# A change to a kernel

A Trainium2 kernel in raw Bass. Each change is traced through the code before it is run; then its result is given, and at the end why.

## The inputs

The reference program's inputs, by name, type and shape:

~~~text
x: float32 [16, 128, 128]
ctx_1024: float32 [16, 128, 128]
fside_Bx16xSxS2_0: float32 [16, 16, 128, 128]
L0_xattn_Wq: float32 [128, 128]
L0_xattn_bq: float32 [128]
L0_xattn_Wk: float32 [128, 128]
L0_xattn_bk: float32 [128]
L0_xattn_Wv: float32 [128, 128]
L0_xattn_bv: float32 [128]
L0_xattn_Wo: float32 [128, 128]
L0_xattn_bo: float32 [128]
L0_ffn_ln1_g: float32 [128]
L0_ffn_ln1_b: float32 [128]
L0_ffn_ln2_g: float32 [128]
L0_ffn_ln2_b: float32 [128]
L0_ffn_wq: float32 [128, 128]
L0_ffn_bq: float32 [128]
L0_ffn_wk: float32 [128, 128]
L0_ffn_bk: float32 [128]
L0_ffn_wv: float32 [128, 128]
L0_ffn_bv: float32 [128]
L0_ffn_wo: float32 [128, 128]
L0_ffn_bo: float32 [128]
L0_ffn_gate_w: float32 [128, 8]
L0_ffn_gate_b: float32 [8]
L0_ffn_w1: float32 [8, 128, 512]
L0_ffn_b1: float32 [8, 512]
L0_ffn_w2: float32 [8, 512, 128]
L0_ffn_b2: float32 [8, 128]
~~~

## The kernel

This version passes the check below. Parts that the changes do not touch are left out, as marked.

~~~python
import numpy as np
from contextlib import ExitStack
import concourse.bass as bass
from concourse import mybir
B, S, D = 16, 128, 128
NH, HD = 16, 8
E, F = 8, 512
FC = F // 128
EPS = 1e-5
SCALE = HD ** -0.5
G = 4
NG = NH // G
PAIR = 2 * S
NPAIR = B // 2
UNROLL = 4
NT = 3
ROWS = NT * NT * HD
KROWS = 96
VC = 32
MASKED = -1e30
TR = D // HD
TQ = S // TR
TILE = 128
NTILES = B * S // TILE + E - 1
TBUF = 4
WIDTH = 2 * D + 1
SELF, CROSS, FFN = 0, 1, 2
PERM_M = NG + 1
def wait(eng, sem, value, apart=None):
    if not isinstance(value, int) or value > 0:
        eng.wait_ge(sem, value)
        if apart is not None and not isinstance(value, int):
            eng.sem_inc(apart, 1)
class Step:
    def __init__(self, eng, layer, t):
        fixed = isinstance(t, int)
        snap = (lambda v: v) if fixed else eng.snap
        self.layer, self.t = layer, t
        self.first = snap(t * UNROLL)
        self.groups = snap(t * (UNROLL * NG))
        self.maxes = snap(t * (UNROLL * PERM_M))
    def batch(self, k):
        return self.first + (B * self.layer + k)
    def group(self, k, g):
        return self.groups + (B * NG * self.layer + k * NG + g)
    def maxuse(self, k, g):
        return self.maxes + (B * PERM_M * (self.layer - 1) + k * PERM_M + g)
    def pair(self, j):
        return self.t * 2 + (NPAIR * self.layer + j)
    def turn(self, j):
        return self.t + (NPAIR // 2 * self.layer + j // 2)
def build(nc, a, out):
    f32, bf16, i32 = mybir.dt.float32, mybir.dt.bfloat16, mybir.dt.int32
    ALU, ACT, AX = mybir.AluOpType, mybir.ActivationFunctionType, mybir.AxisListType
    ctx = ExitStack()
    with ctx:
        def sb(name, shape, dt=f32):
            return ctx.enter_context(nc.sbuf_tensor(name, shape, dt))
        def sem(name):
            return ctx.enter_context(nc.semaphore(name))
# ... lines 61 to 111 left out
        before = sb("before", [128, 128])
# ... lines 113 to 129 left out
        pb = ctx.enter_context(nc.psum_tensor("prep_bank", [128, 512], f32))
        fb = ctx.enter_context(nc.psum_tensor("finish_bank", [128, 512], f32))
        sbk = [ctx.enter_context(nc.psum_tensor(f"score_bank{i}", [128, G * S], f32)) for i in range(2)]
        mbk = [ctx.enter_context(nc.psum_tensor(f"max_bank{i}", [128, G * S], f32)) for i in range(2)]
        obk = [ctx.enter_context(nc.psum_tensor(f"out_bank{i}", [128, NG * S], f32)) for i in range(2)]
        scratch = nc.dram_tensor("parts_scratch", (2, 2, NT, HD, NH, PAIR), bf16, kind="Internal").ap()
        row_elems = NH * PAIR
        routed = nc.dram_tensor("routed_rows", (NTILES * TILE, WIDTH), f32, kind="Internal").ap()
        WRITES, READS = 2 * 16, (NT + 1) * 16
# ... lines 139 to 159 left out
        s_qk = sem("qk_ready")
        s_hi = sem("high_parts")
        s_r1 = sem("first_rest")
        s_mid = sem("middle_parts")
        s_lo = sem("low_parts")
        s_resbias = sem("residual_biased")
# ... lines 166 to 174 left out
        s_oevac = sem("out_copied")
        s_otr = sem("out_transposed")
        s_inv = sem("rowsum_inverted")
        s_invsel = sem("inverse_in_block")
# ... lines 179 to 205 left out
        P_CREDIT, PV_CREDIT, OEV_CREDIT, OTR_CREDIT, RES_CREDIT, MFREE_CREDIT = 2, 4, 2, 2, 1, 2
        SUM_CREDIT, COPY_CREDIT, HN2_CREDIT, MIDT_CREDIT, DN_CREDIT = 2, 2, 1, 1, 1
        block = ctx.enter_context(nc.Block())
        def steps(eng, layer, slot):
            def body(t, last):
                st = Step(eng, layer, t)
                for k in range(UNROLL):
                    slot(st, k, last)
            with eng.Fori(0, B // UNROLL - 1) as t:
                body(t, False)
            body(B // UNROLL - 1, True)
        def tile_slots(eng, slot):
            slot(0, 0)
            with eng.Fori(0, (NTILES - 3) // TBUF) as t:
                for k in range(1, TBUF + 1):
                    slot(eng.snap(t * TBUF + k), k)
            for s in range(NTILES - 2, NTILES + 1):
                slot(s, s)
        def due(s, k, ahead):
            return 0 <= s + ahead < NTILES if isinstance(s, int) else True
        @block.sync
        def _(sp):
# ... lines 228 to 239 left out
            sp.dma_start(gate_b[:], a["gate_b"].partition_broadcast(128)).then_inc(s_w, 16)
            def write_parts(layer, turn, i, pair_no):
                wait(sp, s_lo, pair_no + 1)
                wait(sp, s_stack[i], turn * READS)
                for w in range(1 if layer == SELF else 2):
                    sp.dma_start(scratch[i, w].rearrange("p d h k -> (d h) p k"),
                                 parts[:, i, :, w, :]).then_inc(s_wr[i], 16)
                if layer == SELF:
                    sp.sem_inc(s_wr[i], WRITES // 2)
            def read_stack(layer, turn, i, pair_no):
                wait(sp, s_wr[i], turn * WRITES + WRITES)
                wait(sp, s_e, pair_no * (2 * NG) - 2 * (2 * NG) + 2 * NG)
                wk = 0 if layer == SELF else 1
                for part in range(NT):
                    q_src = bass.AP(tensor=scratch.tensor, offset=scratch[i, 0, part].offset,
                                    ap=[[0, NT], [row_elems, HD], [1, row_elems]])
                    r0 = part * NT * HD
                    sp.dma_start(stack[r0:r0 + NT * HD, i, 0, :, :], q_src).then_inc(s_stack[i], 16)
                k_src = bass.AP(tensor=scratch.tensor, offset=scratch[i, wk].offset,
                                ap=[[0, NT], [row_elems, NT * HD], [1, row_elems]])
                sp.dma_start(stack[0:ROWS, i, 1, :, :], k_src).then_inc(s_stack[i], 16)
            def load_bias(n, batch_no, i, turn):
                wait(sp, s_e, (batch_no - 3) * NG)
                src = a["bias"][bass.ds(n, 1)].rearrange("o h q k -> q (o h) k")
                for half in range(2):
                    heads = slice(half * NH // 2, (half + 1) * NH // 2)
                    sp.dma_start(bias_in[:, i, heads, :], src[:, heads, :]).then_inc(s_bias[i], 16)
            def load_ctx(first, i, pair_no):
                wait(sp, s_t, pair_no - 1)
                sp.dma_start(ctx_in[:, i, :, :],
                             a["ctx"][bass.ds(first, 2)].rearrange("b s d -> s b d")).then_inc(s_ctx[i], 16)
            sp.wait_ge(s_dve_const, 1)
            for layer in (SELF, CROSS, FFN):
                z = Step(sp, layer, 0)
                if layer == CROSS:
# ... lines 275 to 278 left out
                if layer == SELF:
# ... lines 280 to 284 left out
                    sp.dma_start(routed.rearrange("(t p) w -> p t w", p=TILE),
                                 filler[:].unsqueeze(1).to_broadcast([128, NTILES, WIDTH])).then_inc(s_fill, 16)
                write_parts(layer, z.turn(0), 0, z.pair(0))
                read_stack(layer, z.turn(0), 0, z.pair(0))
                write_parts(layer, z.turn(1), 1, z.pair(1))
                def slot(st, k, last):
                    j = k // 2
                    if layer == CROSS and k % 2 == 0 and not last:
                        load_ctx(st.first + 2 * (j + 2), j, st.pair(j + 2))
                    if k % 2 == 0 and not (last and j == 1):
                        read_stack(layer, st.turn(j + 1), (j + 1) % 2, st.pair(j + 1))
                    if layer == CROSS and not (last and k >= 1):
                        load_bias(st.first + (k + 3), st.batch(k + 3), (k + 3) % 4, 0)
                    if k % 2 == 1 and not last:
                        write_parts(layer, st.turn(j + 2), j, st.pair(j + 2))
                steps(sp, layer, slot)
            sp.wait_ge(s_routed, 16 * B)
            def load_values(i, buf):
                wait(sp, s_xT, i + (1 - TBUF))
                sp.dma_start(tile_xn[:, buf, :], routed[bass.ds(i * TILE, TILE), 0:D]).then_inc(s_values[buf], 16)
            def load_residuals(i, buf):
                wait(sp, s_stored[buf], (i - buf) * (16 // TBUF))
                sp.dma_start(tile_res[:, buf, :], routed[bass.ds(i * TILE, TILE), D:WIDTH]).then_inc(s_residuals[buf], 16)
# ... lines 308 to 323 left out
        def _(pool):
# ... lines 325 to 357 left out
            def inverse_deviation(norm_no):
                wait(pool, s_mv, norm_no * 2 + 2, s_apart_pool)
                nc.gpsimd.tensor_scalar(vareps[:], meanvar[:, :, 1], EPS, None, ALU.add).then_inc(s_ve, 1)
                wait(pool, s_ve, norm_no + 1)
                nc.gpsimd.tensor_tensor(rstd[:], vareps[:], minus_half[:], ALU.pow).then_inc(s_rstd, 1)
            def norm_no(st, j):
                return st.pair(j) if st.layer < FFN else (st.t * 4 + (2 * NPAIR + 2 * j))
            def start_pair(st, j):
                inverse_deviation(norm_no(st, j))
                if st.layer == FFN:
                    inverse_deviation(norm_no(st, j) + 1)
                if st.layer != SELF:
                    wait(pool, s_xn, st.pair(j) * 2 + 2)
                    res = x_sb if st.layer == CROSS else y_sb
                    row = rows[:, 1 if st.layer == CROSS else 3, :]
                    for s in range(2):
                        r = res[:, st.first + (2 * j + s), :]
                        last = nc.gpsimd.tensor_tensor(r, r, row, ALU.add)
                    last.then_inc(s_resbias, 1)
            def low_parts(st, j):
                i = j % 2
                n = 1 if st.layer == SELF else 2
                wait(pool, s_mid, st.pair(j) + 1)
                nc.gpsimd.tensor_tensor(parts[:, i, 2, 0:n, :], rest[:, 0:n, :], parts[:, i, 1, 0:n, :],
                                        ALU.subtract).then_inc(s_lo, 1)
            def self_values(st, j):
                wait(pool, s_xn, st.pair(j) * 2 + 2)
                for s in range(2):
                    wait(pool, s_pv, (st.pair(j) * 2 - 2) * NG + PV_CREDIT, s_apart_pool)
                    nc.gpsimd.tensor_copy(vaug[:, (2 * j + s) % UNROLL, :, 0:HD],
                                          xn[:, j % 2, s, :].rearrange("p (d h) -> p h d", d=HD)).then_inc(s_v, 1)
            pool.wait_ge(s_dve_const, 2)
            for layer in (SELF, CROSS, FFN):
                z = Step(pool, layer, 0)
                start_pair(z, 0)
# ... lines 393 to 397 left out
                def slot(st, k, last):
                    j = k // 2
                    if k % 2 == 0 and not last:
                        start_pair(st, j + 2)
                    if k % 2 == 1:
                        if layer == SELF and not (last and j == 1):
                            self_values(st, j + 1)
                        if not last:
                            low_parts(st, j + 2)
                steps(pool, layer, slot)
# ... lines 408 to 422 left out
            def store_tile(i, buf):
                wait(pool, s_sum, i + (1 + SUM_CREDIT), s_apart_pool)
                nc.gpsimd.indirect_dma_start(
                    out=out.rearrange("b s d -> (b s) d"),
                    out_offset=bass.IndirectOffsetOnAxis(ap=tile_res[:, buf, :].bitcast(i32)[:, D:D + 1], axis=0),
                    in_=tile_res[:, buf, 0:D], in_offset=None,
                    bounds_check=B * S - 1, oob_is_err=False).then_inc(s_stored[buf], 16)
# ... lines 430 to 435 left out
        def _(pe):
            def mm(o, lhsT, rhs, start=True, stop=True, **kw):
                return nc.tensor.matmul(o, lhsT, rhs, start=start, stop=stop, **kw)
            def tr(o, src, stop=True):
                return nc.tensor.matmul(o, src, ident[:], start=True, stop=stop, is_transpose=True)
            def transposes(st, j):
                i = j % 2
                wait(pe, s_xn, st.pair(j) * 2 + 2)
                if st.layer == SELF:
                    wait(pe, s_r1, st.pair(j))
                elif st.layer == CROSS:
                    wait(pe, s_ctx[i], st.t * 16 + (j // 2 * 16 + 16))
                for s in range(2):
                    last = tr(pb[:, s * S:(s + 1) * S], xn[:, i, s, :])
                if st.layer == CROSS:
                    for s in range(2):
                        last = tr(pb[:, PAIR + s * S:PAIR + (s + 1) * S], ctx_in[:, i, s, :])
                last.then_inc(s_t, 1)
            def qk_products(st, j):
                i, key_side = j % 2, 1 if st.layer == CROSS else 0
                wq, wk = ("xq", "xk") if st.layer == CROSS else ("fq", "fk")
                wait(pe, s_hT, st.pair(j) + 1 - NPAIR)
                mm(pb[:, 0:PAIR], wx[wq][:], hT[:, i, 0, :])
                mm(pb[:, PAIR:2 * PAIR], wx[wk][:], hT[:, i, key_side, :]).then_inc(s_qkp, 1)
            def v_products(st, j):
                i, key_side = j % 2, 1 if st.layer == CROSS else 0
                wv = wx["xv" if st.layer == CROSS else "fv"]
                for s in range(2):
                    last = mm(pb[:, s * S:(s + 1) * S], hT[:, i, key_side, s * S:(s + 1) * S], wv[:])
                last.then_inc(s_vp, 1)
            def score_maxes(st, k, g):
                wait(pe, s_mfree, st.maxuse(k, g) + (1 - 2 + MFREE_CREDIT))
                if g == 0:
                    wait(pe, s_stack[k // 2 % 2], st.turn(k // 2) * READS + READS)
                i, s, bank = k // 2 % 2, k % 2, mbk[(k * PERM_M + g) % 2]
                for h in range(G):
                    last = mm(bank[:, h * S:(h + 1) * S],
                              stack[:, i, 0, g * G + h, s * S:(s + 1) * S], stack[:, i, 1, g * G + h, s * S:(s + 1) * S])
                last.then_inc(s_mp, 1)
            def max_transposed(st, k):
                wait(pe, s_mparts, st.batch(k) + (1 - B))
                wait(pe, s_mfree, st.maxuse(k, NG) + (1 - 2 + MFREE_CREDIT))
                bank = mbk[(k * PERM_M + NG) % 2]
                nc.tensor.transpose(bank[:].bitcast(bf16)[:, 0:128], maxparts[:], identb[:]).then_inc(s_mp, 1)
            def scores(st, k, g):
                i, s, bank = k // 2 % 2, k % 2, sbk[g % 2]
                wait(pe, s_p, st.group(k, g) + (1 - 2 + P_CREDIT))
                if g == 0:
                    wait(pe, s_stack[i], st.turn(k // 2) * READS + READS)
                    if st.layer == CROSS:
                        wait(pe, s_bias[k % 4], st.t * 32 + 32)
                    if st.layer != SELF:
                        wait(pe, s_mfree, st.maxuse(k, NG) + (1 + MFREE_CREDIT))
                for h in range(G):
                    o, head = bank[:, h * S:(h + 1) * S], g * G + h
                    q = stack[:, i, 0, head, s * S:(s + 1) * S]
                    key = stack[:, i, 1, head, s * S:(s + 1) * S]
                    if st.layer == SELF:
                        mm(o, identb[:], causal[:], stop=False)
                    elif st.layer == CROSS:
                        tr(o, bias_in[:, k % 4, head, :], stop=False)
                    last = mm(o, key, q, start=st.layer == FFN, stop=st.layer == SELF)
                    if st.layer != SELF:
                        last = mm(o, pick[:, head, :], maxT[:, k % 2, :], start=False)
                last.then_inc(s_e, 1)
            def add_outputs(st, k, g):
                wait(pe, s_p, st.group(k, g) + (1 + P_CREDIT))
                if g == 0:
                    wait(pe, s_v, st.batch(k) + (2 - k % 2))
                    wait(pe, s_oevac, st.batch(k) + (1 - 2 + OEV_CREDIT))
                for h in range(G):
                    last = mm(obk[k % 2][VC * h:VC * (h + 1), g * S:(g + 1) * S], vaug[:, k, g * G + h, :],
                              probs[:, g, h * S:(h + 1) * S], tile_position=(0, VC * h))
                last.then_inc(s_pv, 1)
            def out_transposed(st, k):
                wait(pe, s_oevac, st.batch(k) + (1 + OEV_CREDIT))
                wait(pe, s_res, st.batch(k) + (1 - 1 + RES_CREDIT))
                for g in range(NG):
                    last = tr(fb[:, g * S:(g + 1) * S], outT[:, k % 2, g * S:(g + 1) * S])
                last.then_inc(s_otr, 1)
            def attention_transposed(st, k):
                wait(pe, s_att, st.batch(k) + 1)
                tr(fb[:, 0:S], att[:]).then_inc(s_atr, 1)
            def out_projected(st, k):
                if st.layer == CROSS:
                    wait(pe, s_att, st.batch(k) + 1)
                    for d in range(HD):
                        last = mm(fb[:, 0:D], att_sel[:, d, :, :].rearrange("p h t -> p (h t)"), wxo[:, d, :],
                                  start=d == 0, stop=d == HD - 1)
                    last.then_inc(s_oproj, 1)
                else:
                    wait(pe, s_attT, st.batch(k) + (1 - 2 * B))
                    mm(fb[:, 0:D], attT[:], wx["fo"][:]).then_inc(s_oproj, 1)
            pe.sem_inc(s_pv, PV_CREDIT)
            pe.sem_inc(s_otr, OTR_CREDIT)
            pe.sem_inc(s_dn, DN_CREDIT)
            pe.wait_ge(s_pool_const, 12)
            pe.wait_ge(s_dve_const, 4)
            pe.wait_ge(s_w, 16 * 15)
            for layer in (SELF, CROSS, FFN):
                z = Step(pe, layer, 0)
                full = layer != SELF
                for j in range(2):
                    if layer == CROSS and j == 0:
                        pe.wait_ge(s_r1, NPAIR)
                    if layer == FFN and j == 0:
                        pe.wait_ge(s_v, 2 * B)
                    if full and j == 1:
                        wait(pe, s_v, z.batch(2))
                    transposes(z, j)
                    if full:
                        qk_products(z, j)
                        wait(pe, s_qk, z.pair(j) + 1 - NPAIR)
                    if full and j == 0:
                        v_products(z, 0)
                if full:
                    for g in range(NG):
                        score_maxes(z, 0, g)
                    max_transposed(z, 0)
                for g in range(NG // 2):
                    scores(z, 0, g)
                    if full:
                        score_maxes(z, 1, g)
                if full:
                    score_maxes(z, 1, 2)
                def slot(st, k, last):
                    j = k // 2
                    more = not (last and k >= UNROLL - 1)
                    more2 = not (last and k >= UNROLL - 2)
                    next_pair = k % 2 == 1 and not (last and j == 1)
                    pair_after = k % 2 == 0 and not last
                    add_outputs(st, k, 0)
                    if full and more:
                        score_maxes(st, k + 1, 3)
                    scores(st, k, 2)
                    add_outputs(st, k, 1)
                    scores(st, k, 3)
                    if full and more:
                        max_transposed(st, k + 1)
                    add_outputs(st, k, 2)
                    if more:
                        scores(st, k + 1, 0)
                    add_outputs(st, k, 3)
                    if pair_after:
                        if full:
                            wait(pe, s_v, st.batch(2 * (j + 1)))
                        transposes(st, j + 2)
                    if full and more2:
                        score_maxes(st, k + 2, 0)
                    out_transposed(st, k)
                    if more:
                        scores(st, k + 1, 1)
                    if full and more2:
                        score_maxes(st, k + 2, 1)
                    if full and pair_after:
                        qk_products(st, j + 2)
                    if full and next_pair:
                        wait(pe, s_qk, st.pair(j + (1 if last else 2)) + (1 - NPAIR))
                        v_products(st, j + 1)
                    if layer == FFN:
                        attention_transposed(st, k)
                    if full and more2:
                        score_maxes(st, k + 2, 2)
                    if full:
                        out_projected(st, k)
                steps(pe, layer, slot)
            pe.wait_ge(s_v, 3 * B)
            pe.wait_ge(s_res, 3 * B + RES_CREDIT)
            with pe.Fori(0, NPAIR // 2) as t:
                for i in range(2):
                    pe.wait_ge(s_xn, t * 4 + (3 * B + 2 + 2 * i))
                    pe.wait_ge(s_hn2, t * 2 + (i + HN2_CREDIT))
                    for s in range(2):
                        last = tr(pb[:, s * S:(s + 1) * S], xn[:, i, s, :])
                    last.then_inc(s_t, 1)
            pe.wait_ge(s_hn2, NPAIR + HN2_CREDIT)
            for n in range(B):
                last = mm(fb[:, n * E:(n + 1) * E], hn2T[:, n * S:(n + 1) * S], gate_w[:])
            last.then_inc(s_g, 1)
            pe.wait_ge(s_onehot, 1)
            mm(fb[:, 0:B * E], before[:], onehot[:].rearrange("p b e -> p (b e)"))
            mm(fb[:, B * E:2 * B * E], ones[:], onehot[:].rearrange("p b e -> p (b e)")).then_inc(s_rank, 1)
            def expert(i):
                return pe.value_load(tile_expert_i[0:1, i:i + 1] if isinstance(i, int)
                                     else tile_expert_i[0:1, bass.ds(i, 1)], min_val=0, max_val=E - 1)
            def tile_transposed(i, k):
                wait(pe, s_values[k % TBUF], (i - k % TBUF) * (16 // TBUF) + 16)
                wait(pe, s_tT, i - 1)
                tr((pb, fb)[k % 2][:, 0:S], tile_xn[:, k % TBUF, :]).then_inc(s_xT, 1)
            def hidden(i, k):
                e = expert(i)
                wait(pe, s_tT, i + 1)
                wait(pe, s_mid2, i - 1)
                mm(sbk[k % 2][:], hn2T_tile[:, k % 2, :], w1[:, bass.ds(e, 1), :].rearrange("p o f -> p (o f)")).then_inc(s_up, 1)
            def hidden_transposed(i, k):
                wait(pe, s_mid2, i + 1)
                wait(pe, s_midT, i + (1 - 2 + MIDT_CREDIT))
                for c in range(FC):
                    last = tr(mbk[k % 2][:, c * S:(c + 1) * S], mid[:, k % 2, c * 128:(c + 1) * 128])
                last.then_inc(s_midp, 1)
            def expert_output(i, k):
                e = expert(i)
                wait(pe, s_midT, i + (1 + MIDT_CREDIT))
                wait(pe, s_moe_out, i + (1 - 2 + SUM_CREDIT))
                for c in range(FC):
                    last = mm(obk[k % 2][:, 0:D], midT[:, k % 2, c * S:(c + 1) * S],
                              w2[:, bass.ds(e, 1), c, :].rearrange("p o d -> p (o d)"), start=c == 0, stop=c == FC - 1)
                last.then_inc(s_dn, 1)
            pe.wait_ge(s_moe, 64)
            pe.wait_ge(s_route, 1)
            tile_transposed(0, 0)
            tile_transposed(1, 1)
            hidden(0, 0)
            def expert_slot(s, k):
                if due(s, k, 1):
                    hidden(s + 1, k + 1)
                if due(s, k, 0):
                    hidden_transposed(s, k)
                if due(s, k, 2):
                    tile_transposed(s + 2, k + 2)
                if due(s, k, -1):
                    expert_output(s - 1, k - 1)
            tile_slots(pe, expert_slot)
        @block.scalar
        def _(act):
            def take_hT(st, j):
                i = j % 2
                wait(act, s_t, st.pair(j) + 1)
                wait(act, s_vp, st.pair(j) - NPAIR - 1)
                if st.layer == CROSS:
                    nc.scalar.copy(hT[:, i, :, :].rearrange("p a k -> p (a k)"), pb[:]).then_inc(s_hT, 1)
                else:
                    nc.scalar.activation(hT[:, i, 0, :], pb[:, 0:PAIR], ACT.Identity,
                                         bias=cols[:, 5:6], scale=cols[:, 4:5]).then_inc(s_hT, 1)
            def take_qk(st, j):
                wait(act, s_qkp, st.pair(j) + 1 - NPAIR)
                wait(act, s_r1, st.pair(j))
                if st.layer == CROSS:
                    nc.scalar.activation(qk[:, 0, :], pb[:, 0:PAIR], ACT.Identity, bias=xbq_scaled[:], scale=SCALE)
                    nc.scalar.activation(qk[:, 1, :], pb[:, PAIR:2 * PAIR], ACT.Identity,
                                         bias=cols[:, 1:2], scale=1.0).then_inc(s_qk, 1)
                else:
                    nc.scalar.activation(qk[:, 0, :], pb[:, 0:PAIR], ACT.Identity, bias=cols[:, 2:3], scale=1.0)
                    nc.scalar.activation(qk[:, 1, :], pb[:, PAIR:2 * PAIR], ACT.Identity,
                                         bias=cols[:, 3:4], scale=1.0).then_inc(s_qk, 1)
            def high_parts(st, j, writes):
                i = j % 2
                wait(act, s_wr[i], writes)
                if st.layer == SELF:
                    wait(act, s_t, st.pair(j) + 1)
                    nc.scalar.copy(parts[:, i, 0, 0, :], pb[:, 0:PAIR]).then_inc(s_hi, 1)
                else:
                    wait(act, s_qk, st.pair(j) + 1 - NPAIR)
                    nc.scalar.copy(parts[:, i, 0, :, :], qk[:]).then_inc(s_hi, 1)
            def middle_parts(st, j):
                i, n = j % 2, 1 if st.layer == SELF else 2
                wait(act, s_r1, st.pair(j) + 1)
                nc.scalar.copy(parts[:, i, 1, 0:n, :], rest[:, 0:n, :]).then_inc(s_mid, 1)
            def exponentials(st, k, g):
                wait(act, s_e, st.group(k, g) + 1)
                wait(act, s_pv, st.group(k, g) + (1 - 4 + PV_CREDIT))
                nc.scalar.activation(probs[:, g, :], sbk[g % 2][:], ACT.Exp,
                                     scale=1.0 if st.layer == CROSS else SCALE).then_inc(s_p, 1)
            def take_out(st, k):
                wait(act, s_pv, st.group(k, NG) + PV_CREDIT)
                wait(act, s_otr, st.batch(k) + (1 - 2 + OTR_CREDIT))
                nc.scalar.copy(outT[:, k % 2, :], obk[k % 2][:]).then_inc(s_oevac, 1)
            def take_attT(st, k):
                wait(act, s_atr, st.batch(k) + (1 - 2 * B))
                nc.scalar.copy(attT[:], fb[:, 0:S]).then_inc(s_attT, 1)
            act.sem_inc(s_p, P_CREDIT)
            act.sem_inc(s_oevac, OEV_CREDIT)
            act.sem_inc(s_copied, COPY_CREDIT)
            act.sem_inc(s_hn2, HN2_CREDIT)
            act.sem_inc(s_midT, MIDT_CREDIT)
            act.wait_ge(s_dve_const, 5)
            for layer in (SELF, CROSS, FFN):
                z = Step(act, layer, 0)
                full = layer != SELF
                for j in range(2):
                    if full:
                        take_hT(z, j)
                        take_qk(z, j)
                    high_parts(z, j, z.turn(j) * WRITES)
                    middle_parts(z, j)
                for g in range(NG // 2):
                    exponentials(z, 0, g)
                def slot(st, k, last):
                    j = k // 2
                    more = not (last and k >= UNROLL - 1)
                    pair_after = k % 2 == 0 and not last
                    parts_due = k % 2 == 1 and not last
                    exponentials(st, k, 2)
                    if parts_due and full:
                        take_qk(st, j + 2)
                    exponentials(st, k, 3)
                    if parts_due and full:
                        high_parts(st, j + 2, st.turn(j + 2) * WRITES)
                    if pair_after and not full:
                        high_parts(st, j + 2, st.turn(j + 2) * WRITES)
                    if more:
                        exponentials(st, k + 1, 0)
                    take_out(st, k)
                    if pair_after and full:
                        take_hT(st, j + 2)
                    if more:
                        exponentials(st, k + 1, 1)
                    if parts_due:
                        middle_parts(st, j + 2)
                    if layer == FFN:
                        take_attT(st, k)
                steps(act, layer, slot)
            act.wait_ge(s_e, 2 * B * NG)
            with act.Fori(0, NPAIR // 2) as t:
                for i in range(2):
                    n = act.snap(t * 2 + i)
                    act.wait_ge(s_xn, n * 2 + (3 * B + 2))
                    nc.scalar.copy(rows_out[:, bass.ds(n * 2, 2), 0:D], xn[:, i, :, :]).then_inc(s_copied, 1)
                    act.wait_ge(s_t, n + (3 * NPAIR + 1))
                    nc.scalar.activation(hn2T[:, bass.ds(n * PAIR, PAIR)], pb[:, 0:PAIR], ACT.Identity,
                                         bias=cols[:, 7:8], scale=cols[:, 6:7]).then_inc(s_hn2, 1)
            def take_tile(i, k):
                act.wait_ge(s_xT, i + 1)
                wait(act, s_up, i - 1)
                nc.scalar.activation(hn2T_tile[:, k % 2, :], (pb, fb)[k % 2][:, 0:S], ACT.Identity,
                                     bias=cols[:, 7:8], scale=cols[:, 6:7]).then_inc(s_tT, 1)
            def rectify(i, k):
                act.wait_ge(s_midp, i + 1)
                wait(act, s_dn, i + (1 - 2 + DN_CREDIT))
                nc.scalar.activation(midT[:, k % 2, :], mbk[k % 2][:], ACT.Relu).then_inc(s_midT, 1)
            take_tile(0, 0)
            take_tile(1, 1)
            def expert_slot(s, k):
                if due(s, k, 0):
                    rectify(s, k)
                if due(s, k, 2):
                    take_tile(s + 2, k + 2)
            tile_slots(act, expert_slot)
        @block.vector
        def _(dve):
            nc.vector.memset(stack[64:KROWS, :, :, :, :], 0.0).then_inc(s_dve_const, 1)
            nc.vector.memset(vaug[:], 0.0).then_inc(s_chain, 1)
            dve.wait_ge(s_chain, 1)
            nc.vector.memset(vaug[:, :, :, HD:HD + 1], 1.0).then_inc(s_dve_const, 1)
            nc.vector.memset(maxparts[:], 0.0).then_inc(s_dve_const, 1)
            nc.vector.memset(ones[:], 1.0).then_inc(s_chain, 1)
            nc.vector.memset(prefix[:], 0.0).then_inc(s_chain, 1)
            nc.vector.memset(starts[:], 0.0).then_inc(s_chain, 1)
            dve.wait_ge(s_pool_const, 6)
            nc.vector.tensor_copy(identb[:], ident[:]).then_inc(s_dve_const, 1)
            dve.wait_ge(s_w, 16 * 15)
            nc.vector.tensor_scalar(xbq_scaled[:], cols[:, 0:1], SCALE, None, ALU.mult).then_inc(s_dve_const, 1)
            dve.sem_inc(s_res, RES_CREDIT)
            dve.sem_inc(s_mfree, MFREE_CREDIT)
            dve.sem_inc(s_moe_out, SUM_CREDIT)
            dve.sem_inc(s_sum, SUM_CREDIT)
            dve.wait_ge(s_x, 32)
            def norm_no(st, j):
                return st.pair(j) if st.layer < FFN else (st.t * 4 + (2 * NPAIR + 2 * j))
            def row_stats(src, no):
                wait(dve, s_rstd, no, s_apart_dve)
                for s in range(2):
                    last = nc.vector.bn_stats(stats[:, s, :], src(s))
                last.then_inc(s_stats, 1)
                wait(dve, s_stats, no + 1, s_apart_dve)
                for s in range(2):
                    nc.vector.bn_aggr(meanvar[:, s, :], stats[:, s, :]).then_inc(s_mv, 1)
            def normalise(dst, src, no, sem_done):
                wait(dve, s_mv, no * 2 + 2)
                wait(dve, s_rstd, no + 1)
                for s in range(2):
                    nc.vector.tensor_scalar(dst(s), src(s), meanvar[:, s, 0:1], rstd[:, s:s + 1],
                                            ALU.subtract, ALU.mult).then_inc(sem_done, 1)
            def x_rows(st, j):
                return lambda s: x_sb[:, st.first + (2 * j + s), :]
            def y_rows(st, j):
                return lambda s: y_sb[:, st.first + (2 * j + s), :]
            def xn_rows(j, layer=FFN):
                if layer == SELF:
                    return lambda s: xn[:, j % 2, s, :].rearrange("p (d h) -> p h d", d=HD)
                return lambda s: xn[:, j % 2, s, :]
            def norm_stats(st, j):
                row_stats(x_rows(st, j), norm_no(st, j))
            def norm_between(st, j):
                if st.layer == FFN:
                    no = norm_no(st, j)
                    normalise(y_rows(st, j), x_rows(st, j), no, s_y)
                    wait(dve, s_y, st.first + (2 * j + 2))
                    row_stats(y_rows(st, j), no + 1)
            def norm_rows(st, j):
                no = norm_no(st, j) + (1 if st.layer == FFN else 0)
                src = y_rows(st, j) if st.layer == FFN else x_rows(st, j)
                wait(dve, s_t, st.pair(j) - 1)
                if st.layer == SELF:
                    wait(dve, s_v, (st.pair(j) - 1) * 2)
                if st.layer == SELF:
                    rows_in = src
                    src = lambda s: rows_in(s).rearrange("p (h d) -> p h d", d=HD)
                normalise(xn_rows(j, st.layer), src, no, s_xn)
            def first_rest(st, j):
                i = j % 2
                wait(dve, s_hi, st.pair(j) + 1)
                wait(dve, s_lo, st.pair(j))
                if st.layer == SELF:
                    nc.vector.tensor_tensor(rest[:, 0, :], pb[:, 0:PAIR], parts[:, i, 0, 0, :],
                                            ALU.subtract).then_inc(s_r1, 1)
                else:
                    nc.vector.tensor_tensor(rest[:], qk[:], parts[:, i, 0, :, :], ALU.subtract).then_inc(s_r1, 1)
            def take_values(st, j):
                wait(dve, s_vp, st.pair(j) + 1 - NPAIR)
                wait(dve, s_pv, (st.pair(j) * 2 - 2) * NG + PV_CREDIT)
                row = rows[:, 0 if st.layer == CROSS else 2, :]
                for s in range(2):
                    nc.vector.tensor_tensor(vaug[:, (2 * j + s) % UNROLL, :, 0:HD],
                                            pb[:, s * S:(s + 1) * S].rearrange("p (h d) -> p h d", d=HD),
                                            row.rearrange("p (h d) -> p h d", d=HD), ALU.add).then_inc(s_v, 1)
            def row_maxes(st, k, g):
                bank = mbk[(k * PERM_M + g) % 2]
                if st.layer == CROSS and g == 0:
                    wait(dve, s_bias[k % 4], (st.t + k // 4) * 32 + 32)
                wait(dve, s_mp, st.maxuse(k, g) + 1, s_apart_dve)
                if st.layer == CROSS:
                    for h in range(G):
                        head = g * G + h
                        last = nc.vector.tensor_tensor_reduce(
                            out=bank[:, h * S:(h + 1) * S], in0=bank[:, h * S:(h + 1) * S], in1=bias_in[:, k % 4, head, :], scale=1.0,
                            scalar=-3.0e38, op0=ALU.add, op1=ALU.max, accum_out=rowmax[:, head:head + 1])
                else:
                    last = nc.vector.tensor_reduce(rowmax[:, g * G:(g + 1) * G],
                                                   bank[:].rearrange("p (h k) -> p h k", h=G), AX.X, ALU.max)
                last.then_inc(s_mfree, 1)
            def max_parts(st, k):
                wait(dve, s_mfree, st.maxuse(k, NG) + MFREE_CREDIT)
                nc.vector.tensor_scalar(maxparts[:, 0:NH], rowmax[:], -1.0, None, ALU.mult).then_inc(s_mhi, 1)
                wait(dve, s_mhi, st.batch(k) + (1 - B))
                nc.vector.scalar_tensor_tensor(out=maxparts[:, NH:2 * NH], in0=rowmax[:], scalar=-1.0,
                                               in1=maxparts[:, 0:NH], op0=ALU.mult,
                                               op1=ALU.subtract).then_inc(s_mparts, 1)
            def take_maxT(st, k):
                wait(dve, s_mp, st.maxuse(k, NG) + 1)
                wait(dve, s_e, (st.batch(k) - 1) * NG)
                nc.vector.tensor_copy(maxT[:, k % 2, :],
                                      mbk[(k * PERM_M + NG) % 2][:].bitcast(bf16)[:, 0:128]).then_inc(s_mfree, 1)
            def attention(st, k):
                wait(dve, s_otr, st.batch(k) + (1 + OTR_CREDIT))
                o = fb[:].rearrange("p (h c) -> p h c", c=VC)
                nc.vector.reciprocal(rowsum_inv[:], o[:, :, HD]).then_inc(s_inv, 1)
                wait(dve, s_inv, st.batch(k) + 1)
                if st.layer == CROSS:
                    nc.vector.tensor_tensor(inv_sel[:], rowsum_inv[:].unsqueeze(2).to_broadcast([128, NH, TQ]),
                                            in_block[:].unsqueeze(1).to_broadcast([128, NH, TQ]),
                                            ALU.mult).then_inc(s_invsel, 1)
                    wait(dve, s_invsel, st.batch(k) + (1 - B))
                    nc.vector.tensor_tensor(
                        att_sel[:], o[:, :, 0:HD].rearrange("p h d -> p d h").unsqueeze(3).to_broadcast([128, HD, NH, TQ]),
                        inv_sel[:].unsqueeze(1).to_broadcast([128, HD, NH, TQ]), ALU.mult).then_inc(s_att, 1)
                    return
                nc.vector.tensor_tensor(att[:].rearrange("p (h d) -> p h d", d=HD), o[:, :, 0:HD],
                                        rowsum_inv[:].unsqueeze(2).to_broadcast([128, NH, HD]),
                                        ALU.mult).then_inc(s_att, 1)
                if st.layer == SELF:
                    wait(dve, s_att, st.batch(k) + 1)
                    r = x_sb[:, st.first + k, :]
                    nc.vector.tensor_tensor(r, r, att[:], ALU.add).then_inc(s_res, 1)
            def residual(st, k):
                res = x_sb if st.layer == CROSS else y_sb
                if k % 2 == 0:
                    wait(dve, s_resbias, st.pair(k // 2) + (1 - NPAIR))
                wait(dve, s_oproj, st.batch(k) + (1 - B))
                r = res[:, st.first + k, :]
                nc.vector.tensor_tensor(r, fb[:, 0:D], r, ALU.add).then_inc(s_res, 1)
            for layer in (SELF, CROSS, FFN):
                z = Step(dve, layer, 0)
                full = layer != SELF
                if layer != SELF:
                    wait(dve, s_res, B * layer + RES_CREDIT)
                for j in range(2):
                    norm_stats(z, j)
                    norm_between(z, j)
                    norm_rows(z, j)
                    first_rest(z, j)
                    if full and j == 0:
                        take_values(z, 0)
                if full:
                    for g in range(NG):
                        row_maxes(z, 0, g)
                    max_parts(z, 0)
                    take_maxT(z, 0)
                    for g in range(NG - 1):
                        row_maxes(z, 1, g)
                def slot(st, k, last):
                    j = k // 2
                    more = not (last and k >= UNROLL - 1)
                    more2 = not (last and k >= UNROLL - 2)
                    next_pair = k % 2 == 1 and not (last and j == 1)
                    pair_after = k % 2 == 0 and not last
                    rest_due = k % 2 == 1 and not last
                    if pair_after:
                        norm_stats(st, j + 2)
                    if full and more:
                        row_maxes(st, k + 1, 3)
                        max_parts(st, k + 1)
                    if pair_after:
                        norm_between(st, j + 2)
                    if full and more:
                        take_maxT(st, k + 1)
                    if pair_after:
                        norm_rows(st, j + 2)
                    if rest_due:
                        first_rest(st, j + 2)
                    if full and more2:
                        row_maxes(st, k + 2, 0)
                    attention(st, k)
                    if full and more2:
                        row_maxes(st, k + 2, 1)
                    if full and next_pair:
                        take_values(st, j + 1)
                    if full and more2:
                        row_maxes(st, k + 2, 2)
                    if full:
                        residual(st, k)
                steps(dve, layer, slot)
            dve.wait_ge(s_res, 3 * B + RES_CREDIT)
            with dve.Fori(0, NPAIR // 2) as t:
                for i in range(2):
                    n = dve.snap(t * 2 + i)
                    rows_of = lambda s: y_sb[:, n * 2 + s, :]
                    row_stats(rows_of, n + 4 * NPAIR)
                    dve.wait_ge(s_t, n + (3 * NPAIR - 1))
                    dve.wait_ge(s_copied, n + (1 - 2 + COPY_CREDIT))
                    normalise(xn_rows(i), rows_of, n + 4 * NPAIR, s_xn)
            chain = [4]
            def link(ins):
                chain[0] += 1
                ins.then_inc(s_chain, 1)
                dve.wait_ge(s_chain, chain[0])
            over_b = lambda t: t.unsqueeze(1).to_broadcast([128, B, E])
            over_e = lambda t: t.unsqueeze(2).to_broadcast([128, B, E])
            dve.wait_ge(s_g, 1)
            link(nc.vector.tensor_tensor(logits[:], fb[:, 0:B * E].rearrange("p (b e) -> p b e", e=E),
                                         over_b(gate_b[:]), ALU.add))
            link(nc.vector.tensor_reduce(best[:], logits[:], AX.X, ALU.max))
            link(nc.vector.tensor_tensor(is_best[:], logits[:], over_e(best[:]), ALU.is_equal))
            link(nc.vector.scalar_tensor_tensor(out=place[:], in0=is_best[:], scalar=-float(E), in1=over_b(expert_no[:]),
                                                op0=ALU.mult, op1=ALU.add))
            link(nc.vector.tensor_reduce(first_best[:], place[:], AX.X, ALU.min))
            nc.vector.scalar_tensor_tensor(
                out=onehot[:], in0=over_e(first_best[:]), scalar=float(E), in1=over_b(expert_no[:]),
                op0=ALU.add, op1=ALU.is_equal).then_inc(s_onehot, 1)
            dve.wait_ge(s_rank, 1)
            half_b, half_e = B // 2, E // 2
            link(nc.vector.tensor_copy(prefix[:, 0, half_b:, :],
                                       fb[:, B * E:2 * B * E].rearrange("p (b e) -> p b e", e=E)))
            i, step = 0, 1
            while step < B:
                link(nc.vector.tensor_tensor(prefix[:, 1 - i, half_b:, :], prefix[:, i, half_b:, :],
                                             prefix[:, i, half_b - step:half_b - step + B, :], ALU.add))
                i, step = 1 - i, step * 2
            link(nc.vector.tensor_tensor(over_end[:], prefix[:, i, half_b + B - 1, :].unsqueeze(2).to_broadcast([128, E, B]),
                                         tile_ends[:].unsqueeze(1).to_broadcast([128, E, B]), ALU.is_gt))
            link(nc.vector.tensor_reduce(starts[:, 0, half_e:], over_end[:], AX.X, ALU.add))
            j, step = 0, 1
            while step < E:
                link(nc.vector.tensor_tensor(starts[:, 1 - j, half_e:], starts[:, j, half_e:],
                                             starts[:, j, half_e - step:half_e - step + E], ALU.add))
                j, step = 1 - j, step * 2
            start = starts[:, j, half_e - 1:half_e - 1 + E]
            link(nc.vector.tensor_tensor(place_in[:], fb[:, 0:B * E].rearrange("p (b e) -> p b e", e=E),
                                         prefix[:, i, half_b - 1:half_b - 1 + B, :], ALU.add))
            link(nc.vector.scalar_tensor_tensor(out=place[:], in0=over_b(start), scalar=float(TILE), in1=place_in[:],
                                                op0=ALU.mult, op1=ALU.add))
            link(nc.vector.tensor_tensor(place_in[:], place[:], onehot[:], ALU.mult))
            link(nc.vector.tensor_reduce(position[:], place_in[:], AX.X, ALU.add))
            link(nc.vector.tensor_copy(position_i[:], position[:]))
            link(nc.vector.tensor_tensor(started[:], tile_no[0:1, :].unsqueeze(2).to_broadcast([1, NTILES, E]),
                                         starts[0:1, j, half_e - 1:half_e - 1 + E].unsqueeze(1).to_broadcast([1, NTILES, E]),
                                         ALU.is_ge))
            link(nc.vector.tensor_reduce(tile_expert[:], started[:], AX.X, ALU.add))
            nc.vector.tensor_scalar(tile_expert_i[:], tile_expert[:], -1.0, None, ALU.add).then_inc(s_route, 1)
            dve.wait_ge(s_route, 1)
            dve.wait_ge(s_moe, 64)
            def expert(i):
                return dve.value_load(tile_expert_i[0:1, i:i + 1] if isinstance(i, int)
                                      else tile_expert_i[0:1, bass.ds(i, 1)], min_val=0, max_val=E - 1)
            def hidden_biased(i, k):
                e = expert(i)
                dve.wait_ge(s_up, i + 1)
                wait(dve, s_midp, i - 1)
                nc.vector.tensor_tensor(mid[:, k % 2, :], sbk[k % 2][:],
                                        b1_rows[:, bass.ds(e, 1), :].rearrange("p o f -> p (o f)"),
                                        ALU.add).then_inc(s_mid2, 1)
            def tile_summed(i, k):
                e = expert(i)
                dve.wait_ge(s_dn, i + (1 + DN_CREDIT))
                wait(dve, s_sum, i + (1 - 2 + SUM_CREDIT))
                nc.vector.tensor_tensor(moe[:, k % 2, :], obk[k % 2][:, 0:D],
                                        b2_rows[:, bass.ds(e, 1), :].rearrange("p o d -> p (o d)"),
                                        ALU.add).then_inc(s_moe_out, 1)
                dve.wait_ge(s_moe_out, i + (1 + SUM_CREDIT))
                dve.wait_ge(s_residuals[k % TBUF], (i - k % TBUF) * (16 // TBUF) + 16)
                r = tile_res[:, k % TBUF, 0:D]
                nc.vector.tensor_tensor(r, r, moe[:, k % 2, :], ALU.add).then_inc(s_sum, 1)
            hidden_biased(0, 0)
            def expert_slot(s, k):
                if due(s, k, 1):
                    hidden_biased(s + 1, k + 1)
                if due(s, k, -1):
                    tile_summed(s - 1, k - 1)
            tile_slots(dve, expert_slot)
def kernel(**inputs):
# ... lines 1046 to 1063 left out
    aps = {k: nc.dram_tensor("in_" + k, v.shape, mybir.dt.from_np(v.dtype), kind="ExternalInput").ap()
           for k, v in arrays.items()}
    out = nc.dram_tensor("out", (B, S, D), mybir.dt.float32, kind="ExternalOutput").ap()
# ... lines 1067 to 1070 left out
~~~

## The check

Each version is built for the chip and then run in the instruction-level simulator with its race detector on. The run must end, and the outputs must be finite and agree with the reference within bounds. A version can fail by a data race, a semaphore race, a deadlock, NaN or inf, wrong values, a read of memory that it has not written, or a refusal by the build. The simulator fills memory that was never written with NaN and refuses most reads of bytes that still belong to an earlier tile.

## Change 1, to the kernel above

~~~diff
--- before.py
+++ after.py
@@ -576,13 +576,13 @@
                     if more:
                         scores(st, k + 1, 0)
                     add_outputs(st, k, 3)
+                    if full and more2:
+                        score_maxes(st, k + 2, 0)
+                    out_transposed(st, k)
                     if pair_after:
                         if full:
                             wait(pe, s_v, st.batch(2 * (j + 1)))
                         transposes(st, j + 2)
-                    if full and more2:
-                        score_maxes(st, k + 2, 0)
-                    out_transposed(st, k)
                     if more:
                         scores(st, k + 1, 1)
                     if full and more2:
@@ -726,24 +726,24 @@
                     pair_after = k % 2 == 0 and not last
                     parts_due = k % 2 == 1 and not last
                     exponentials(st, k, 2)
-                    if parts_due and full:
-                        take_qk(st, j + 2)
                     exponentials(st, k, 3)
-                    if parts_due and full:
-                        high_parts(st, j + 2, st.turn(j + 2) * WRITES)
-                    if pair_after and not full:
-                        high_parts(st, j + 2, st.turn(j + 2) * WRITES)
+                    if parts_due:
+                        middle_parts(st, j + 2)
                     if more:
                         exponentials(st, k + 1, 0)
                     take_out(st, k)
-                    if pair_after and full:
-                        take_hT(st, j + 2)
+                    if pair_after:
+                        if full:
+                            take_hT(st, j + 2)
+                        else:
+                            high_parts(st, j + 2, st.turn(j + 2) * WRITES)
                     if more:
                         exponentials(st, k + 1, 1)
-                    if parts_due:
-                        middle_parts(st, j + 2)
                     if layer == FFN:
                         take_attT(st, k)
+                    if pair_after and full:
+                        take_qk(st, j + 2)
+                        high_parts(st, j + 2, st.turn(j + 2) * WRITES)
                 steps(act, layer, slot)
             act.wait_ge(s_e, 2 * B * NG)
             with act.Fori(0, NPAIR // 2) as t:
@@ -935,16 +935,18 @@
                     if full and more:
                         row_maxes(st, k + 1, 3)
                         max_parts(st, k + 1)
-                    if pair_after:
-                        norm_between(st, j + 2)
+                    if rest_due:
+                        first_rest(st, j + 2)
                     if full and more:
                         take_maxT(st, k + 1)
                     if pair_after:
-                        norm_rows(st, j + 2)
-                    if rest_due:
-                        first_rest(st, j + 2)
+                        norm_between(st, j + 2)
+                        if layer != FFN:
+                            norm_rows(st, j + 2)
                     if full and more2:
                         row_maxes(st, k + 2, 0)
+                    if pair_after and layer == FFN:
+                        norm_rows(st, j + 2)
                     attention(st, k)
                     if full and more2:
                         row_maxes(st, k + 2, 1)
~~~

### Trace

1. Hunks in order.
 - PE `slot`: `transposes(st, j + 2)` with its `s_v` wait moves behind `score_maxes(st, k + 2, 0)` and `out_transposed(st, k)`. It touches pb, mbk, fb, `s_t`, `s_mp`, `s_otr`.
 - ACT `slot`: `middle_parts` moves up, ahead of `exponentials(k+1, 0)`. `take_qk` and the full-layer `high_parts` move from the odd slot to the end of the preceding even slot. SELF `high_parts` moves behind `take_out`. It touches qk, parts, rest, pb.
 - DVE `slot`: `first_rest` moves ahead of `take_maxT`; `norm_between` moves behind it; FFN `norm_rows` moves behind `row_maxes(k+2, 0)`.
 - No count, shape or index changes.

2. Trip names: in slot k=0, pair P=2 is prepared. In k=1 its odd work runs, with j+2 again 2. In k=2 and k=3, P=3. In the last trip `not last` switches off all preparation, on all three engines alike.

3. Does PE block at transposes(2) in CROSS, k=0? It needs `s_v` >= batch(2)=18, from the prologue's `take_values(z, 0)` on top of the 16 of SELF. It needs `s_xn` for pair 2, from DVE `norm_rows` in slot 0. Ahead of that DVE runs `row_maxes(1,3)`, `max_parts(1)`, `take_maxT(1)`; PE issues `score_maxes(1,3)` and `max_transposed(1)` earlier in slot 0. `load_ctx` for pair 2 waits only for transposes of pair 0. No cycle here.

4. FFN: `norm_rows` now follows `row_maxes(2,0)`. Does that wait for something behind transposes? `score_maxes(2,0)` precedes transposes on PE. It needs `s_mfree` through use (1,3), freed by `row_maxes(1,3)`, and the stack of pair 1. That stack comes from `read_stack`, fed by the prologue's `write_parts(z.turn(1), ...)`; its `s_e` wait covers only earlier scores. In a middle trip the stack comes from the previous odd slot's `low_parts`. `attention(k)` still follows `norm_rows`, so `out_transposed` before transposes costs nothing: it needs `take_out(k)` and the residual of k-1.

5. Can `take_qk(2)` at the end of ACT slot 0 hang? It waits `s_qkp` for pair 2. PE reaches `qk_products` after `scores(1,1)`, freed by `exponentials(0,3)`, and after `score_maxes(2,1)`, whose use minus two is (1,4), freed by `take_maxT(1)`. `s_hT` comes from `take_hT(2)`, earlier on ACT. In FFN `take_attT(0)` precedes `take_qk`; its source `attention_transposed(0)` needs `attention(0)`, and `qk_products` is already ahead. It completes.

6. Is qk overwritten while still read? `wait(act, s_r1, st.pair(j))` with P=2 demands `first_rest` of pairs 0 and 1. Each waited for its own `s_hi`, so both readers are finished. That line closes the question.

7. Is parts[:, 0] overwritten during pair 0's DMA? `high_parts` keeps `wait(act, s_wr[i], writes)`, with turn(2)*WRITES covering pair 0's writes. Pair 2's increments on that semaphore need `s_lo` for pair 2, which follows this wait.

8. Odd slot k=1: ACT holds at `middle_parts(2)` for `s_r1`. DVE reaches `first_rest(2)` after `row_maxes(2,3)` and `max_parts(2)`. PE's `score_maxes(2,3)` needs only `add_outputs(1,0)`, whose probs were made in slot 0. `first_rest` needs `s_hi` from slot 0's end and `s_lo` for pair 1. No dependence on ACT work behind `middle_parts`. For `rest`, `wait(dve, s_lo, st.pair(j))` follows the older `s_mid`, so both readers are done.

9. Bank pb: transposes, `take_hT`, `qk_products`, `take_qk` alternate under `s_t`, `s_hT`, `s_qkp`. Then `v_products(1)` in slot 1 waits `s_qk` for pair 2, now set in slot 0; `take_values(1)` follows, and transposes(3) waits `s_v` for batch(4). The PSUM page of the Trainium skill makes unsynchronised engines on one bank and quadrant an error; these waits separate them. hT[0] is rewritten by `take_hT(2)` only after `s_vp` for pair 0.

10. SELF: transposes(2) waits `s_r1` for pairs 0 and 1, and `high_parts(2)` waits `s_t`, behind `take_out(0)`, which `out_transposed(0)` needs. `first_rest(2)` then reads pb after `s_hi`. xn reuse keeps the `s_t` and `s_v` waits.

11. FFN meanvar and rstd: between `norm_between` and the later `norm_rows` only `row_maxes` runs, writing rowmax and reading mbk. No other `row_stats` intervenes. Lines using `s_apart_dve` have a purpose partly left out; their counts stay monotone.

12. No fault found. The riskiest access is the earlier `take_qk` write to qk and read of pb, closed by its `s_r1` and `s_qkp` waits and by PE's `s_qk` wait. The forecast is a pass.

Verdict before the run: it passes the check (chance of passing: 90 in 100).

### Result

The version passed the check.

## Why change 1 passed

A near version deadlocked:

~~~text
DeadlockException: Deadlock detected!
simulate(): machine quiescent with 8 timeline(s) still parked — deadlock:
  Core 0: ACT waits for PE, PE waits for ACT.
  The program has branches, so an instruction said to be still to come may never run.
  Core 0: ACT is stuck at I-4308 (TensorCopy, kernel.py:686): transposed (Sem124) is 2 and must be >= 3. PE I-1150 (Matmult, kernel.py:440) would add 1, but comes 8 instructions after I-1134, where PE is stuck; 11 more instructions would add to it.
[cut]
~~~

From that version to this one:

~~~diff
--- before.py
+++ after.py
@@ -730,11 +730,12 @@
                     if parts_due:
                         middle_parts(st, j + 2)
-                    if pair_after and not full:
-                        high_parts(st, j + 2, st.turn(j + 2) * WRITES)
                     if more:
                         exponentials(st, k + 1, 0)
                     take_out(st, k)
-                    if pair_after and full:
-                        take_hT(st, j + 2)
+                    if pair_after:
+                        if full:
+                            take_hT(st, j + 2)
+                        else:
+                            high_parts(st, j + 2, st.turn(j + 2) * WRITES)
                     if more:
                         exponentials(st, k + 1, 1)
~~~

The easiest break is in SELF. `high_parts` waits `wait(act, s_t, st.pair(j) + 1)`, fed by `transposes(st, j + 2)`, which now stands behind `out_transposed(st, k)` on PE. That call waits `s_oevac` at `st.batch(k) + (1 + OEV_CREDIT)`: for batch 0, 3, of which 2 are credit, so ACT's `take_out(0)` must come first. In the passing version it does: `take_out(st, k)` precedes the `else:` branch's `high_parts`.

The near version called `high_parts` before `exponentials(st, k + 1, 0)` and `take_out`. Its message fits pair 2: `transposed` is 2 and must be >= 3, with ACT and PE waiting on each other. The message names I-1134 but not its wait; likely it is `out_transposed(0)` waiting for `take_out(0)`.

The original also put SELF `high_parts` before `take_out`, but its `transposes` preceded `out_transposed`. The rule comes from the code's waits and from the Trainium skill's TensorE page: ScalarE's queue is strict FIFO and matmuls keep program order. For full layers, `take_out` before `take_hT`, and in FFN `take_hT` before `take_attT` (PE has `qk_products` ahead of `attention_transposed`), avoid the same kind of cycle. A chip execution is not run.

The trace in hindsight. Step 10 decided it: SELF `high_parts(2)` sits behind `take_out(0)`, which `out_transposed(0)` needs. Step 12 instead ranked the earlier `take_qk` as the riskiest access; the near run shows the SELF order was the tight one.

Step 8 is false in "needs only `add_outputs(1,0)`": `score_maxes(2,3)` also waits `s_mfree`. Its use is 13, so the wait is 14; less the credit of 2, that is 12 releases, through use 11, which is (2,1). `row_maxes(2,1)` stands in the preceding DVE slot, so no cycle follows.

Step 11 rested partly on left-out lines for `s_apart_dve`; the pass settles that doubt for the simulator only.

To carry over. When a PE producer is moved behind another PE call, check that no engine waits for that producer ahead of the work the other call needs; here ACT's `take_out` had to precede SELF `high_parts`.
